# A change to a kernel

A Trainium2 kernel in raw Bass. Each change is traced through the code before it is run; then its result is given, and at the end why.

## The inputs

From the reference program:

~~~python
kernel_name = 'mk_cond_resid_d4_seqx_r8_055f47'
~~~

The reference program's inputs, by name, type and shape:

~~~text
x: float32 [8, 128, 512]
itok_B_2_6: int32 [8]
itok_B_1_7: int32 [8]
itok_B_0_23: int32 [8]
itok_Bx16_0_63: int32 [8, 16]
itok_B_207_1644: int32 [8]
L0_cond_W_gate: float32 [1376, 512]
L0_cond_W_up: float32 [1376, 512]
L0_cond_W_down: float32 [512, 1376]
L0_cond_A_gate: float32 [1, 16, 16, 512]
L0_cond_B_gate: float32 [1, 16, 1376, 16]
L0_cond_A_up: float32 [1, 16, 16, 512]
L0_cond_B_up: float32 [1, 16, 1376, 16]
L0_cond_A_down: float32 [1, 16, 16, 1376]
L0_cond_B_down: float32 [1, 16, 512, 16]
L1_cond_weight: float32 [512, 512]
L1_cond_bias: float32 [512]
L1_cond_lora_a_weights: float32 [8, 16, 512]
L1_cond_lora_b_weights: float32 [8, 512, 16]
L1_cond_scaling_factors: float32 [8]
L2_cond_W: float32 [512, 512]
L2_cond_b: float32 [512]
L2_cond_lora_As: float32 [32, 512, 16]
L2_cond_lora_Bs: float32 [32, 16, 512]
L3_cond_Wq: float32 [4096, 512]
L3_cond_Wk: float32 [1024, 512]
L3_cond_Wv: float32 [1024, 512]
L3_cond_Wo: float32 [512, 4096]
L3_cond_q_norm_w: float32 [128]
L3_cond_k_norm_w: float32 [128]
L3_cond_k_cache: float32 [64, 32, 8, 128]
L3_cond_v_cache: float32 [64, 32, 8, 128]
~~~

## The kernel

This version passes the check below. Parts that the changes do not touch are left out, as marked.

~~~python
from collections import namedtuple
from contextlib import ExitStack
import numpy as np
import concourse.bass as bass
from concourse import mybir
F32 = mybir.dt.float32
F32R = mybir.dt.float32r
I32 = mybir.dt.int32
F16 = mybir.dt.float16
ALU = mybir.AluOpType
ACT = mybir.ActivationFunctionType
AX = mybir.AxisListType
P = 128
B, S, H = 8, 128, 512
KT = H // P
R = 16
# ... lines 17 to 20 left out
BLK = 4
NT = B * S
TB = BLK * S
D, HQ, HK = 128, 32, 8
REP = HQ // HK
PAGES, PSIZE, NPP = 64, 32, 16
L = NPP * PSIZE
LT = L // P
NK = L + S
JT = NK // P
G = 2
NPAIR = HK // G
HP = G * REP
# ... lines 34 to 39 left out
FIRST = 1
# ... lines 41 to 43 left out
NCHUNK = 3 * KT + HP
PASSES = ((0, 0), (0, 1), (1, 0))
HALF = REP // 2
LIFT = 15.0 * float(np.log(2.0))
class Count:
    def __init__(self, sem, base=0):
        self.sem, self.base, self.n = sem, base, 0
# ... lines 51 to 53 left out
    def value(self, back=0):
        return self.base + (self.n - back)
def build_program(nc, a):
# ... lines 57 to 61 left out
    with ctx:
        def sem(name):
            return ctx.enter_context(nc.semaphore(name))
        def tensor(scope, name, shape, dt=F32):
            return scope.enter_context(nc.sbuf_tensor(name, shape, dt))
        bank = [ctx.enter_context(nc.psum_tensor(f"bank{i}", [P, 512], F32)) for i in range(2)]
        wide = [ctx.enter_context(nc.psum_tensor(f"wide{i}", [P, 1024], F32)) for i in range(2)]
        tail = [ctx.enter_context(nc.psum_tensor(f"tail{i}", [P, 512], F32)) for i in range(2)]
# ... lines 70 to 219 left out
        m_free = [sem(f"tokens_copied{i}") for i in range(2)]
# ... lines 221 to 248 left out
        with nc.Block() as block:
            @block.sync
            def _(sp):
# ... lines 252 to 266 left out
                own = adapter_of(0, R)
# ... lines 268 to 287 left out
                own = adapter_of(1, 8)
# ... lines 289 to 294 left out
                own = adapter_of(2, 32)
# ... lines 296 to 343 left out
            def _(pool):
                prepare, low_weights, number_keys, split_keys, clear_bias, run_attention = attention.gpsimd(pool)
# ... lines 346 to 556 left out
            def _(act_e):
                ac = nc.scalar
# ... lines 559 to 585 left out
                def high_silu(j):
                    for c in range(2):
# ... lines 588 to 590 left out
                        ac.activation(silu[:, c, :], gate_up_place(j, c, 0), ACT.Silu).then_inc(s_si, 1)
                def high_t():
                    for c in range(2):
                        for w in range(2):
                            act_e.wait_ge(s_tm, 2 * c + w + 1)
                            ac.copy(t_hl[:, w, half(c)], tm[:, w, :]).then_inc(s_thi, 1)
                def high_rows(i, dst):
                    act_e.wait_ge(s_rraw[i], 32)
                    ac.copy(dst[:, :, 0, :], rows_raw[:, :, :]).then_inc(s_rhi, 1)
                    ac.copy(dst[4 * R:8 * R, :, 1, :], rows_raw[4 * R:8 * R, :, :]).then_inc(s_rhi, 1)
                def high_down(j):
# ... lines 602 to 606 left out
                    ac.copy(wd_hl(j)[:, 0, :], w_raw[:, wd_slot(j), :]).then_inc(s_wdhi, 1)
                def high_act(n):
# ... lines 609 to 614 left out
                    ac.copy(act_hl[:, n % 2, 0, :], act[:, j, half(c)]).then_inc(s_acthi, 1)
# ... lines 616 to 622 left out
                def high_w12(i, dst):
                    act_e.wait_ge(s_w12[i], 16)
                    act_e.wait_ge(s_d, 2 * FT if i else FT + 6)
                    ac.copy(dst[:, 0], w_raw[:, :, :]).then_inc(s_w12hi, 1)
                def high_tail(stage):
# ... lines 628 to 630 left out
                    ac.copy(th[0:4 * R, stage % 2, 0, :], tm[0:4 * R, stage % 2, :]).then_inc(s_thih, 1)
                    ac.copy(th[:, stage % 2, 1, :], tm[:, stage % 2, :]).then_inc(s_thih, 1)
                def updated(stage):
                    c = stage % 2
                    for h in range(KT):
# ... lines 636 to 638 left out
                        ac.copy(x_half(0, h, c), in_samples(xT[:, h, half(c)])).then_inc(s_xh, 1)
                act_e.wait_ge(s_wr[0], 16)
                ac.copy(wT[:, 0, 0, 0, :, :], w_gu[:, 0, 0]).then_inc(s_whi0, 1)
                high_x(0)
                act_e.wait_ge(s_wup, 16)
                ac.copy(wT[:, 0, 1, 0, :, :], w_gu[:, 0, 1]).then_inc(s_whi0, 1)
# ... lines 645 to 716 left out
                def token(i):
                    act_e.wait_ge(m_full[0], i // 2 + 1)
                    ac.copy(x_tok[:, i, :], token_place(i)).then_inc(m_free[0], 1)
# ... lines 720 to 723 left out
            def _(dve):
                step = Count(s_dve)
                v = nc.vector
                def then(ins):
                    step.inc(ins)
                    dve.wait_ge(s_dve, step.value())
                def low_x0(c):
                    for k in range(KT):
                        dve.wait_ge(s_xhi0, c * KT + k + 1)
                        v.tensor_tensor(x_half(1, k, c), in_samples(xT[:, k, half(c)]), x_half(0, k, c), ALU.subtract).then_inc(s_xlo0, 1)
                def low_gate_up(j):
                    dve.wait_ge(s_whi0, 2 * j + 2)
                    v.tensor_tensor(wT[:, j % 2, :, 1, :, :], w_gu[:, j % 2], wT[:, j % 2, :, 0, :, :], ALU.subtract).then_inc(s_wlo0, 2)
                def low_first(w):
                    dve.wait_ge(s_whi0, w + 1)
                    v.tensor_tensor(wT[:, 0, w, 1, :, :], w_gu[:, 0, w], wT[:, 0, w, 0, :, :], ALU.subtract).then_inc(s_wlo0, 1)
                def low_b(n):
# ... lines 741 to 744 left out
                    v.tensor_tensor(b_hl[i][6 * R:8 * R, q, :], b_raw[i][6 * R:8 * R, q, :],
                                    flat(act_hl[6 * R:8 * R, n % 2], "i n")[:, 0:width], ALU.subtract).then_inc(s_blo, 1)
# ... lines 747 to 753 left out
                def low_t(c, w):
                    dve.wait_ge(s_thi, 2 * c + w + 1)
                    v.tensor_tensor(t_hl[2 * R:2 * 2 * R, w, half(c)], tm[2 * R:2 * 2 * R, w, :], t_hl[2 * R:2 * 2 * R, w, half(c)],
                                    ALU.subtract).then_inc(s_tlo, 1)
# ... lines 758 to 761 left out
                def low_down(j):
                    dve.wait_ge(s_wdhi, j + 1)
                    v.tensor_tensor(wd_hl(j)[:, 1, :], w_raw[:, wd_slot(j), :], wd_hl(j)[:, 0, :], ALU.subtract).then_inc(s_wdlo, 1)
                def low_act(n):
                    c, j = divmod(n, FT)
                    dve.wait_ge(s_acthi, n + 1)
                    v.tensor_tensor(act_hl[:, n % 2, 1, :], act[:, j, half(c)], act_hl[:, n % 2, 0, :], ALU.subtract).then_inc(s_actlo, 1)
                def low_rows(i, dst):
                    dve.wait_ge(s_rhi, 2 * i + 2)
                    v.tensor_tensor(dst[0:4 * R, :, 1, :], rows_raw[0:4 * R, :, :], dst[0:4 * R, :, 0, :], ALU.subtract).then_inc(s_rlo, 1)
                def low_a12(i, dst):
                    for c in range(2):
                        dve.wait_ge(s_a12hi, 2 * i + c + 1)
                        parts = [dst[:, c, :, p * BLK * R:(p + 1) * BLK * R].rearrange("p k (s r) -> p k s r", s=BLK) for p in range(2)]
                        v.tensor_tensor(parts[1], a12_raw[i][:, c * BLK:(c + 1) * BLK].rearrange("p s k r -> p k s r"), parts[0],
                                        ALU.subtract).then_inc(s_a12lo, 1)
                def low_w12(i, dst):
                    dve.wait_ge(s_w12hi, i + 1)
                    v.tensor_tensor(dst[:, 1], w_raw[:, :, :], dst[:, 0], ALU.subtract).then_inc(s_w12lo, 1)
# ... lines 781 to 788 left out
                def low_tail(stage):
                    c = stage % 2
                    dve.wait_ge(s_thih, 2 * stage + 2)
                    v.tensor_tensor(th[4 * R:8 * R, c, 0, :], tm[0:4 * R, c, :], th[0:4 * R, c, 0, :], ALU.subtract).then_inc(s_tloh, 1)
                def update(stage, bias, quarters=range(KT)):
                    c = stage % 2
                    for h in quarters:
                        dve.wait_ge(s_grp, stage * KT + h + 1)
                        if bias is None:
                            ins = v.tensor_tensor(xT[:, h, half(c)], quarter(stage, h), xT[:, h, half(c)], ALU.add)
                        else:
                            ins = v.scalar_tensor_tensor(xT[:, h, half(c)], quarter(stage, h), bias[:, h:h + 1], xT[:, h, half(c)], ALU.add, ALU.add)
                        ins.then_inc(s_x1, 1)
                def low_x(stage):
                    c = stage % 2
                    for h in range(KT):
                        dve.wait_ge(s_xh, stage * KT + h + 1)
                        v.tensor_tensor(x_half(1, h, c), in_samples(xT[:, h, half(c)]), x_half(0, h, c), ALU.subtract).then_inc(s_xl, 1)
# ... lines 807 to 840 left out
                angle, turned = trig_out[:, 0, :, :], trig_out[:, 1, :, :]
# ... lines 842 to 846 left out
                def reduced(i, shift):
# ... lines 848 to 858 left out
                    if i:
                        v.tensor_scalar(turned[:, 0, 0:1], pos[:, 0:1], 0.0, None, ALU.mult).then_inc(s_trig, 1)
# ... lines 861 to 872 left out
                def token(i):
                    dve.wait_ge(m_full[1], i // 2 + 1)
                    v.tensor_copy(x_tok[:, i, :], token_place(i)).then_inc(m_free[1], 1)
# ... lines 876 to 899 left out
                for j in range(FT):
# ... lines 901 to 906 left out
                    if j == 4:
                        for c in range(2):
                            dve.wait_ge(s_adhi, c + 1)
                            hi, lo = (ad_hl[:, :, c, i * BLK * R:(i + 1) * BLK * R].rearrange("p j (s r) -> p j s r", s=BLK) for i in range(2))
                            v.tensor_tensor(lo, ad_raw[:, c * BLK:(c + 1) * BLK, :].rearrange("p s (j r) -> p j s r", r=R), hi,
                                            ALU.subtract).then_inc(s_adlo, 1)
# ... lines 913 to 971 left out
                def low_quarter(h):
                    dve.wait_ge(s_xh, 5 * KT + h + 1)
                    v.tensor_tensor(x_half(1, h, 1), in_samples(xT[:, h, half(1)]), x_half(0, h, 1), ALU.subtract).then_inc(s_xl, 1)
# ... lines 975 to 979 left out
def build_attention(nc, a, tensor, sem, bank, wide, tail, ident, seq_f, table, prime, ss, var, rs, nt, mx, nm, den, rden, rden_rows, q_scale,
# ... lines 981 to 995 left out
    raw0, raw = (place(o, n, [P, REP, NK]) for n, o in (("first_raw", 135168), ("raw", 45056)))
    parts0, parts = ([place(o + i * 5120, f"{n}{i}", [P, 2, HALF, NK], F16) for i in range(2)] for n, o in (("first_parts", 45056), ("parts", 135168)))
    turned0 = place(82944, "turned0", [P, 2, HALF * JT, S], F16)
    turned = [[turned0[:, 0], turned0[:, 1]], [place(o, f"turned1_{i}", [P, HALF * JT, S], F16)[:, :, :] for i, o in enumerate((183296, 205824))]]
    spread = place(135168, "spread", [P, G, REP * S])
    k_raw = place(155648, "k_raw", [P, NPP, G, PSIZE])
    xTb = place(159744, "xTb", [P, 2, KT, S], F32R)
    bias = place(168960, "bias", [P, NK])
    kT = place(172032, "kT", [P, G, NK], F32R)
    kT_low = place(177152, "kT_low", [P, G, NK], F32R)
    qk = place(182272, "qk", [P, G, D])
# ... lines 1007 to 1019 left out
    s_k = sem("cached_keys_loaded")
# ... lines 1021 to 1023 left out
    s_khi = sem("cached_keys_high_part_ready")
# ... lines 1025 to 1034 left out
    s_kc = sem("new_keys_copied")
# ... lines 1036 to 1038 left out
    s_sfull = sem("scores_full")
# ... lines 1040 to 1047 left out
    s_o = sem("values_copied")
    s_y = sem("out_share_full")
    s_yadd = sem("out_share_copied")
    s_out = sem("out_share_stored")
    s_last = sem("last_out_loaded")
    s_lastadd = sem("last_share_added")
    s_laststored = sem("last_out_stored")
    s_ohi = sem("values_high_part_copied")
# ... lines 1056 to 1062 stand in the diff
    s_seen = sem("probs_seen_by_sync")
    c_full = [sem(f"chunk_full{i}") for i in range(2)]
    c_free = [sem(f"chunk_free{i}") for i in range(2)]
    FRONT, BACK = (3, 3), (1, 0)
    NHIGH = 3
# ... lines 1068 to 1076 left out
    def chunks_done(pair, count):
        return pair * NCHUNK + count
    def uses(slot):
        return len(range(slot, NCHUNK, NRING))
# ... lines 1081 to 1084 left out
    EARLY = {"next": ((), (0, 1), (2,), (), (3,), (4,), (5,)), "out": ((), (), (12,), (), (13, 14), (15,), ()), None: ((),) * 7}
    def late(extra, h):
        if extra == "next":
# ... lines 1088 to 1095 left out
    def turns(eng, turn):
# ... lines 1097 to 1100 left out
        for pair in range(NPAIR):
# ... lines 1102 to 1107 left out
            turn(pair, B - 1, before(pair * B + B - 1), True, True, True, "next" if more else None, True, more)
# ... lines 1109 to 1112 left out
    def gpsimd(pool):
# ... lines 1114 to 1116 left out
        def prepare():
            for i, primed in enumerate((s_vs, s_pv, s_carry, c_free[0], c_free[1], t_free[0], t_free[1],
                                        s_sfree, s_o, s_yadd, s_rope, s_klo)):
                nc.gpsimd.memset(prime[:, i:i + 1], 0.0).then_inc(primed, FIRST)
            nc.gpsimd.memset(prime[:, 17:18], 0.0).then_inc(s_sfull, HP)
# ... lines 1122 to 1124 left out
        def number_keys():
            nc.gpsimd.iota(key_no[:, :], [[1, L]], base=0, channel_multiplier=0,
                           allow_small_or_imprecise_dtypes=True).then_inc(s_keyno, 1)
        def clear_bias():
            nc.gpsimd.memset(bias[:, L:NK], 0.0).then_inc(s_keyno, 1)
        CARRIES = 8
        NCARRY = CARRIES * B
# ... lines 1132 to 1144 stand in the diff
            for i in range(first, end):
                pool.wait_ge(s_whi, chunks_done(pair, i + 1))
                nc.gpsimd.tensor_tensor(weight_place(i, 1), w_ring[i % NRING][:, :], weight_place(i, 0), ALU.subtract).then_inc(s_wlo, 1)
        def share_room(u, stored):
# ... lines 1149 to 1151 left out
        def add_share(u, b, n):
            pool.wait_ge(s_yadd, u + 1 + FIRST)
            carry(n)
            nc.gpsimd.dma_start(out[bass.ds(b, 1)].rearrange("o p h -> (o p) h"), y[:, :], accum_op=ALU.add).then_inc(s_out, 16)
        def split_values(u, n, high_too):
            if high_too:
                pool.wait_ge(s_vnew, u + 1)
                pool.wait_ge(s_v, u * (16 * NPP) + 16 * NPP)
                pool.wait_ge(s_pv, u * G + FIRST)
                carry(n)
                nc.gpsimd.tensor_copy(vt[0][:, :, :], v_raw[:, :, :]).then_inc(s_vhi, 1)
                pool.wait_ge(s_vhi, u + 1)
            else:
# ... lines 1165 to 1179 stand in the diff
                pool.wait_ge(s_th[0], u + 1)
                pool.wait_ge(s_tl, u * 2 + 1)
            carry(n)
            nc.gpsimd.tensor_copy(prT[1][:, k * HALF:(k + 1) * HALF].rearrange("p h j q -> p (h j) q"), turned[k][1]).then_inc(s_tl, 1)
        def turn(pair, b, n, share, then_x, extra=None, rest_low=None, left=()):
            u = unit(pair, b)
            own = chunk_pair(pair, extra)
            first_turn = extra and share is None
            if then_x is not None:
                pool.wait_ge(s_q1, u + 1)
                carry(n)
                if first_turn:
                    pool.wait_ge(s_xs[0], 16 * BLK)
                load_x(then_x)
                n = n + 1
            if extra == "next":
                pool.wait_ge(s_rope, u * G + 1 + FIRST)
                low_weights(own, 0, 2)
            if share is not None:
                add_share(u - 2, share, n)
# ... lines 1200 to 1206 stand in the diff
            if extra == "next":
                low_weights(own, 2, 6)
            elif extra == "out" and not first_turn:
                low_weights(own, 3 * KT, 4 * KT)
            if first_turn:
                pool.wait_ge(s_grp, 6 * KT)
                clear_bias()
            share_room(u, share is not None)
            if first_turn:
# ... lines 1216 to 1218 left out
                pool.wait_ge(s_step, u * NSTEP + MASKED)
                low_weights(own, 3 * KT, 3 * KT + 2)
                for i in range(2):
                    pool.wait_ge(m_full[i], B // 2)
# ... lines 1223 to 1252 stand in the diff
            turn(0, 1, 7, None, 2, left=LEFT)
            BEGUN = 14
            with pool.Fori(0, NPAIR - 1) as pair:
                with pool.Fori(0, B - 3) as b:
                    turn(pair, b + 2, pair * NCARRY + b * CARRIES + BEGUN, b, b + 3)
                turn(pair, B - 1, pair * NCARRY + (BEGUN + CARRIES * (B - 3)), B - 3, 0, "next")
# ... lines 1259 to 1267 left out
        return prepare, low_weights, number_keys, split_keys, clear_bias, run
    def sync(sp):
        def pages_of(site, b):
            held = [sp.alloc_register(f"page{site}_{j}") for j in range(NPP)]
            sp.load(held, table[0:1, bass.ds(b, 1), :].rearrange("p b j -> p (b j)"))
            return [sp.snap(r, donate=True, min_val=0, max_val=PAGES - 1) for r in held]
        def load_keys(pair, b, pages):
            sp.wait_ge(s_klo, unit(pair, b) + FIRST)
            for j, page in enumerate(pages):
                sp.dma_start(k_raw[:, j, :, :].rearrange("p g s -> p (g s)"),
                             k_pages[bass.ds(page * NPAIR + pair, 1)].rearrange("o d n -> (o d) n")).then_inc(s_k, 16)
        def load_rope(pair, b):
            sp.wait_ge(s_rope, unit(pair, b) * G + FIRST)
            sp.dma_start(rope[:, :, :].rearrange("p i d -> p (i d)"),
                         rope_scratch[bass.ds(b, 1)].rearrange("o p n -> (o p) n")).then_inc(s_ropel, 16)
        def load_values(pair, b, pages):
            sp.wait_ge(s_vs, unit(pair, b) + FIRST)
            for j, page in enumerate(pages):
                i = j % (P // PSIZE)
                sp.dma_start(v_raw[i * PSIZE:(i + 1) * PSIZE, j // (P // PSIZE), :],
                             v_pages[bass.ds(page * NPAIR + pair, 1)].rearrange("o s n -> (o s) n")).then_inc(s_v, 16)
        def load_weights(pair, first, end):
            for i in range(first, end):
                if not isinstance(pair, int) or i >= NRING:
                    sp.wait_ge(s_wlo, room(pair, i))
                chunk = a["pair_weights"][pair * NCHUNK + i] if isinstance(pair, int) else a["pair_weights"][bass.ds(pair * NCHUNK + i, 1)].rearrange("o p n -> (o p) n")
# ... lines 1294 to 1310 stand in the diff
            load_rope(pair, b)
            turn_probs(unit(pair, b) - 1)
            load_values(pair, b, pages)
        def run():
            with sp.Fori(0, NPAIR - 1) as pair:
# ... lines 1316 to 1330 left out
                load_weights(pair + 1, 4 * KT, NCHUNK)
# ... lines 1332 to 1342 left out
    def tensor_engine(pe, rest):
        def turn(pair, b, before, front, back, share, extra, projected, ahead):
            n, u, w = unit(pair, b), unit(pair, b - 1), unit(pair, b - 2)
            full = [Count(c, before[i]) for i, c in enumerate(c_full)]
            def begin(i):
                pe.wait_ge(c_free[i], full[i].value() + FIRST)
            first_turn = isinstance(b, int) and b == 0
# ... lines 1350 to 1378 left out
            def probs_wide(g, w):
                pe.wait_ge(s_exp, u * HP + HP)
                pe.wait_ge(t_free[w], u + FIRST)
# ... lines 1382 to 1390 left out
            def values(g, w):
                pe.wait_ge(s_phi, u * 3 + w + 1)
                sums(g, (2 * w, 2 * w + 1), (0, 1), 0)
                pe.wait_ge(t_free[w], u + 1 + FIRST)
# ... lines 1395 to 1400 left out
            def score(h):
                if h < 2:
                    pe.wait_ge(t_free[h], n + FIRST)
                    pe.wait_ge(s_sfree, n * HP + FIRST)
                else:
                    pe.wait_ge(s_sfree, n * HP + (h - 1) + FIRST)
# ... lines 1407 to 1413 left out
                last.then_inc(s_sfull, 1)
# ... lines 1415 to 1430 left out
            def output(place, of, h0, m):
                g = h0 // REP
                if g:
                    pe.wait_ge(s_ohi, of * G + g + 1)
                else:
                    pe.wait_ge(s_o, of * G + 1 + FIRST)
                for o_part, w_parts in ((0, (0, 1)), (1, (0,))):
                    if g and o_part:
                        pe.wait_ge(s_o, of * G + g + 1 + FIRST)
# ... lines 1440 to 1444 left out
            if share:
                pe.wait_ge(s_wlo, chunks_done(pair, 0) if isinstance(b, int) and b < 2 else chunks_done(pair, NCHUNK))
# ... lines 1447 to 1457 left out
            if back:
                for k in range(2):
                    pe.wait_ge(s_th[k], u + 1)
                pe.wait_ge(s_vs, u + 1 + FIRST)
                pe.wait_ge(s_o, u * G + FIRST)
# ... lines 1463 to 1469 left out
            if front:
                if not back:
                    rest.fourth_quarter()
                pe.wait_ge(s_rope, n * G + 2 + FIRST)
# ... lines 1474 to 1483 left out
            if back:
                pe.wait_ge(s_yadd, u + FIRST)
# ... lines 1486 to 1491 left out
            if front:
                begin(0)
                pe.wait_ge(s_klo, n + 1 + FIRST)
                if not back:
                    for i in range(2):
                        pe.wait_ge(m_free[i], BLK // 2)
                    pe.wait_ge(s_x1, 5 * KT + 2)
                for h in range(HP):
                    if h == REP:
                        pe.wait_ge(c_free[1], rotated + FIRST)
# ... lines 1502 to 1506 left out
                if not back:
                    for i in range(2):
                        pe.wait_ge(m_free[i], B // 2)
        turns(pe, turn)
    def scalar(act):
        ac = nc.scalar
        def high_weights(pair, i):
            act.wait_ge(s_wl[i % NRING], loaded(pair, i))
            ac.copy(weight_place(i, 0), w_ring[i % NRING][:, :]).then_inc(s_whi, 1)
        def turn(pair, b, before, front, back, share, extra, projected, ahead, rest):
# ... lines 1517 to 1521 left out
            def squares(i, h0, m, first=None):
                for h in range(m):
                    head = bank[i][:, h * D:(h + 1) * D]
                    if m == G:
                        to = head
                    else:
                        to = (wide[0][:, i * H:(i + 1) * H] if back else first_squares[:, i, :])[:, h * D:(h + 1) * D]
                    last = ac.activation(to, head, ACT.Square, accum_out=ss[:, h0 + h:h0 + h + 1])
                    if h == 0 and first:
                        last.then_inc(first, 1)
                last.then_inc(c_free[i], 1)
            def high(bank_no, nth, dst, src):
                act.wait_ge(c_full[bank_no], before[bank_no] + nth)
                ac.copy(dst, src).then_inc(s_high, 1)
            def high_probs(w):
                act.wait_ge(t_full[w], u + 1)
                if not front:
                    act.wait_ge(s_ph, 1)
                ac.copy(prT[0][:, :, 2 * w:2 * w + 2, :].rearrange("p h j q -> p j h q"),
# ... lines 1541 to 1547 stand in the diff
            def copy_values(g):
                act.wait_ge(s_norm, u * G + g + 1)
# ... lines 1550 to 1555 stand in the diff
                act.wait_ge(s_pv, n * G + FIRST)
                ac.copy(vt[0][:, :, :], v_raw[:, :, :]).then_inc(s_vhi, 1)
            def exponential(h):
                act.wait_ge(s_nm, n * HP + h + 1)
                scores = probs(h)
                ac.activation(scores, scores, ACT.Exp, bias=nm[:, h:h + 1], scale=q_scale[:, 0, head(h)],
                              accum_out=den[:, h:h + 1]).then_inc(s_exp, 1)
            def early(place):
                for i in EARLY[extra if back else None][place]:
# ... lines 1565 to 1567 left out
                    high_weights(chunk_pair(pair, extra), i)
            def store_shares():
                act.wait_ge(s_rden, u * 2 + 2)
                for i in range(P // BLOCK):
                    act.dma_start(share_scratch[:, i * BLOCK:(i + 1) * BLOCK], rden_rows[i * BLOCK:i * BLOCK + HP, :]).then_inc(s_den, 16)
            def spread_shares():
                act.wait_ge(s_den, u * (16 * P // BLOCK) + 16 * P // BLOCK)
                act.wait_ge(s_turned[0][1], u * 16 + 16)
# ... lines 1576 to 1595 stand in the diff
                squares(1, 0, REP)
                early(0)
                arrive()
                squares(0, REP + G, REP, s_q1)
                if not back:
                    act.wait_ge(s_xs[0], 16 * BLK)
                    for i in range(3 * KT, 4 * KT):
                        high_weights(pair, i)
            if back:
# ... lines 1605 to 1610 stand in the diff
                ac.copy(y[:, :], tail[1][:, :]).then_inc(s_yadd, 1)
            if back:
                spread_shares()
            early(2)
            if front:
                high(1, 2, qT[:, 0, :], bank[1][:, :])
                early(3)
                high(0, 3, kT[:, :, L:NK], bank[0][:, 0:G * S].rearrange("p (g c) -> p g c", g=G))
# ... lines 1619 to 1622 left out
            if front:
                high(1, 3, qT[:, 1, :], bank[1][:, :])
            if back:
                high_probs(1)
                act.wait_ge(c_full[0], before[0] + (4 if front else 1))
                ac.copy(prT[0][:, :, JT - 1, :], bank[0][:, :].rearrange("p (h q) -> p h q", h=REP)).then_inc(s_phi, 1)
                copy_values(0)
            early(6)
            if front and back and extra:
                high_values()
            if back and not front:
# ... lines 1634 to 1636 left out
            if front:
                for h in range(HP):
                    for i in late(extra, h):
                        high_weights(chunk_pair(pair, extra), i)
                    exponential(h)
                    if back and h == 0:
                        copy_values(1)
                    if not back and h in (1, 3):
# ... lines 1645 to 1651 stand in the diff
                act.wait_ge(s_xs[1], 16 * (BLK - 2))
        def first_rope():
            ac.copy(rope[:, :, :], rope_all[:, 0].rearrange("p i j d -> p (i j) d")).then_inc(s_ropel, 16)
        def run(rest):
            turns(act, lambda *args: turn(*args, rest))
        return high_weights, first_rope, run
    def vector(dve, rest):
        v = nc.vector
        half = D // 2
        def turn(pair, b, before, front, back, share, extra, projected, ahead):
# ... lines 1662 to 1664 left out
            def then(ins):
                at.inc(ins)
                dve.wait_ge(s_step, at.value())
# ... lines 1668 to 1675 left out
            def root_begin():
                dve.wait_ge(c_free[0], before[0] + 2 + FIRST)
                then(v.tensor_scalar(var[:, :], ss[:, :], 1.0 / D, EPS, ALU.mult, ALU.add))
                then(v.tensor_scalar(rs[:, :].bitcast(I32), var[:, :].bitcast(I32), -0.5, float(0x5F3759DF), ALU.mult, ALU.add))
            def newton(to):
# ... lines 1681 to 1683 left out
                then(v.scalar_tensor_tensor(to, t_, 1.5, y_, ALU.add, ALU.mult))
            def scales():
                v.tensor_scalar(q_scale[:, 0, :], root, SCALE, None, ALU.mult)
                then(v.tensor_scalar(q_scale[:, 1, :], root, -SCALE, None, ALU.mult))
            def rotate(h0, m0, kinds):
                for k0, m, kind, q in kinds:
                    o, s = ra[:, k0:k0 + m, :], spare[:, k0 - h0:k0 - h0 + m, :]
                    cos_w, sin_w = (rope[:, 2 * kind + i:2 * kind + i + 1, :] for i in range(2))
                    v.tensor_tensor(o, q, cos_w.to_broadcast([P, m, D]), ALU.mult)
                    v.tensor_tensor(s[:, :, 0:half], q[:, :, half:D], sin_w[:, :, 0:half].to_broadcast([P, m, half]), ALU.mult)
                    last = v.tensor_tensor(s[:, :, half:D], q[:, :, 0:half], sin_w[:, :, half:D].to_broadcast([P, m, half]), ALU.mult)
                    if k0 == 0:
                        last.then_inc(s_q0, 1)
                then(last)
                return v.tensor_tensor(ra[:, h0:h0 + m0, :], ra[:, h0:h0 + m0, :], spare[:, 0:m0, :], ALU.add)
            keys_in_psum = tail[0][:, 0:G * D].rearrange("p (h d) -> p h d", d=D)
            first_q, second_q = (bank[i][:, :].rearrange("p (h d) -> p h d", d=D) for i in (1, 0))
            def low_probs(w):
                if not front:
                    dve.wait_ge(s_pv, u * G + 1 + FIRST)
                dve.wait_ge(s_phi, u * 3 + w + 1)
                low, high_part = (t[:, :, 2 * w:2 * w + 2, :].rearrange("p h j q -> p j h q") for t in (prT[1], prT[0]))
                v.tensor_tensor(low, wide[w][:, :].rearrange("p (j h q) -> p j h q", j=2, h=REP), high_part, ALU.subtract).then_inc(t_free[w], 1)
            def low_new():
# ... lines 1708 to 1717 stand in the diff
                dve.wait_ge(s_high, n * NHIGH + nth)
                v.tensor_tensor(dst, src, high_part, ALU.subtract).then_inc(c_free[i], 1)
            def mask_max(h):
                dve.wait_ge(s_sfull, n * HP + h + 1 + HP)
                v.memset(tick[:, 0:1], 0.0)
                scores = wide[h % 2][:, :].rearrange("p (c k) -> p c k", c=2)[:, :, 0:NK // 2]
                masked = pr[h - REP][:, :] if h >= REP else (raw if back else raw0)[:, h, :]
                v.tensor_tensor_reduce(halves(masked), scores, halves(bias[:, :]), 1.0, -3.0e38, ALU.add, ALU.max,
                                       mx[:, h:h + 1]).then_inc(s_sfree, 1)
                dve.wait_ge(s_sfree, n * HP + h + 1 + FIRST)
                v.tensor_scalar(nm[:, h:h + 1], mx[:, h:h + 1], q_scale[:, 1, head(h)], LIFT, ALU.mult, ALU.add).then_inc(s_nm, 1)
            def mask_keys():
                then(v.tensor_scalar(bias[:, 0:L], key_no[:, :], seq_f[:, bass.ds(b, 1)], NEG, ALU.is_ge, ALU.mult))
            def shares():
                dve.wait_ge(s_exp, u * HP + HP)
                v.reciprocal(rden[:, 0:HP], den[:, :]).then_inc(s_rden, 1)
                dve.wait_ge(s_rden, u * 2 + 1)
                v.transpose(rden_rows[:, :], rden[:, :]).then_inc(s_rden, 1)
            def normalise(g):
                dve.wait_ge(s_pv, u * G + g + 1 + FIRST)
                dve.wait_ge(s_spread, u * 16 + 16)
                v.tensor_tensor(tail[g][:, :], tail[g][:, :], spread[:, g, :], ALU.mult).then_inc(s_norm, 1)
            def low_values(g):
                dve.wait_ge(s_ohi, u * G + g + 1)
                v.tensor_tensor(oT[:, g, 1, :], tail[g][:, :], oT[:, g, 0, :], ALU.subtract).then_inc(s_o, 1)
            if front:
# ... lines 1744 to 1750 stand in the diff
                dve.wait_ge(c_free[0], before[0] + 2 + FIRST)
                rotate(REP + G, REP, ((REP + G, REP, 0, second_q),)).then_inc(s_rope, 1)
            if front:
                root_begin()
                for to in (rs[:, :], rs[:, :], root):
                    newton(to)
# ... lines 1757 to 1759 left out
                if back:
                    rotate(REP + G, REP, ((REP + G, REP, 0, second_q),)).then_inc(s_rope, 1)
                low(1, 1, qT_low[:, 0, :], bank[1][:, :], qT[:, 0, :])
                if not back:
                    rest.update(2)
                low(2, 0, kT_low[:, :, L:NK], bank[0][:, 0:G * S].rearrange("p (g c) -> p g c", g=G), kT[:, :, L:NK])
# ... lines 1766 to 1772 left out
            if front:
                low(3, 1, qT_low[:, 1, :], bank[1][:, :], qT[:, 1, :])
            if back:
                low_probs(1)
                low_new()
                if front:
                    mask_keys()
                normalise(0)
                if not front:
# ... lines 1782 to 1787 left out
            if front:
                for h in range(HP):
# ... lines 1790 to 1793 left out
                        low_values(0)
                    if back and h == 3:
                        low_values(1)
                    if not back and h < 2:
# ... lines 1798 to 1805 stand in the diff
    return Attention(sync, gpsimd, tensor_engine, scalar, vector)
_NAMES = ["itok_B_2_6", "itok_B_1_7", "itok_B_0_23", "itok_Bx16_0_63", "itok_B_207_1644",
          "L1_cond_bias", "L1_cond_scaling_factors", "L2_cond_b",
          "L3_cond_q_norm_w",
          "L3_cond_k_norm_w"]
def laid_out(inputs):
# ... lines 1812 to 1830 left out
    for i, (first, end) in enumerate(B_TILES):
# ... lines 1832 to 1838 left out
    for pair in range(NPAIR):
        heads, group = slice(pair * HP * D, (pair + 1) * HP * D), slice(pair * G * D, (pair + 1) * G * D)
# ... lines 1841 to 1856 left out
~~~

## The check

Each version is built for the chip and then run in the instruction-level simulator with its race detector on. The run must end, and the outputs must be finite and agree with the reference within bounds. A version can fail by a data race, a semaphore race, a deadlock, NaN or inf, wrong values, a read of memory that it has not written, or a refusal by the build. The simulator fills memory that was never written with NaN and refuses most reads of bytes that still belong to an earlier tile.

## Change 1, to the kernel above

~~~diff
--- before.py
+++ after.py
@@ -1056,7 +1056,7 @@
     t_full = [sem(f"probs_transposed{i}") for i in range(2)]
     t_free = [sem(f"probs_copied{i}") for i in range(2)]
     s_half = sem("probs_first_part_ready")
-    s_rest = sem("probs_second_part_ready")
+    s_rest = [sem(f"probs_second_part_ready{k}") for k in range(2)]
     s_turned = [[sem(f"probs_part{i}_turned{k}") for i in range(2)] for k in range(2)]
     s_th = [sem(f"turned_probs_high_part_ready{k}") for k in range(2)]
     s_tl = sem("turned_probs_low_part_ready")
@@ -1132,13 +1132,17 @@
         def carry(n):
             pool.wait_ge(s_carry, n + FIRST)
             nc.gpsimd.tensor_tensor(tick[:, 2:3], tick[:, 1:2], tick[:, 1:2], ALU.add).then_inc(s_carry, 1)
-        def split_keys(u, n):
-            pool.wait_ge(s_k, u * (16 * NPP) + 16 * NPP)
-            pool.wait_ge(s_sfull, u * HP + HP)
-            carry(n)
+        def split_keys(u, n, high_too=True):
             cached = kT[:, :, 0:L].rearrange("p g (j s) -> p j g s", s=PSIZE)
-            nc.gpsimd.tensor_copy(cached, k_raw[:, :, :, :]).then_inc(s_khi, 1)
-            pool.wait_ge(s_khi, u + 1)
+            if high_too:
+                pool.wait_ge(s_k, u * (16 * NPP) + 16 * NPP)
+                pool.wait_ge(s_sfull, u * HP + HP)
+                carry(n)
+                nc.gpsimd.tensor_copy(cached, k_raw[:, :, :, :]).then_inc(s_khi, 1)
+                pool.wait_ge(s_khi, u + 1)
+            else:
+                pool.wait_ge(s_khi, u + 1)
+                carry(n)
             nc.gpsimd.tensor_tensor(kT_low[:, :, 0:L].rearrange("p g (j s) -> p j g s", s=PSIZE), k_raw[:, :, :, :], cached,
                                     ALU.subtract).then_inc(s_klo, 1)
         def low_weights(pair, first, end):
@@ -1165,15 +1169,15 @@
                 pool.wait_ge(s_vhi, u + 1)
                 carry(n)
             nc.gpsimd.tensor_tensor(vt[1][:, :, :], v_raw[:, :, :], vt[0][:, :, :], ALU.subtract).then_inc(s_vs, 1)
-        def halve(u, n, k, first_turn, rest_too):
+        def halve(u, n, k, first_turn):
             pool.wait_ge(s_exp, u * HP + HALF * (k + 1))
             carry(n)
             src, dst = (raw0, parts0) if first_turn else (raw, parts)
-            heads = src[:, k * HALF:(k + 1) * HALF, :]
-            nc.gpsimd.tensor_copy(dst[k][:, 0], heads).then_inc(s_half, 1)
-            if rest_too:
-                pool.wait_ge(s_half, u * 2 + k + 1)
-                nc.gpsimd.tensor_tensor(dst[k][:, 1], heads, dst[k][:, 0], ALU.subtract).then_inc(s_rest, HALF)
+            nc.gpsimd.tensor_copy(dst[k][:, 0], src[:, k * HALF:(k + 1) * HALF, :]).then_inc(s_half, 1)
+        def make_rest(u, k, first_turn):
+            pool.wait_ge(s_half, u * 2 + k + 1)
+            src, dst = (raw0, parts0) if first_turn else (raw, parts)
+            nc.gpsimd.tensor_tensor(dst[k][:, 1], src[:, k * HALF:(k + 1) * HALF, :], dst[k][:, 0], ALU.subtract).then_inc(s_rest[k], HALF)
         def low_turned(u, n, k):
             pool.wait_ge(s_turned[k][1], u * 16 + 16)
             if k:
@@ -1200,7 +1204,7 @@
                 n = n + 1
             if not first_turn:
                 pool.wait_ge(s_rope, u * G + G + FIRST)
-                split_keys(u, n)
+                split_keys(u, n, not extra)
                 n = n + 1
             if left:
                 low_weights(0, *left)
@@ -1223,30 +1227,32 @@
                 pool.wait_ge(s_xlast, 16 * (B // 4))
                 split_values(u, n, True)
                 for k in range(2):
-                    halve(u, n + 1 + k, k, True, False)
-                low_weights(own, 3 * KT + 2, 4 * KT)
+                    halve(u, n + 1 + k, k, True)
+                make_rest(u, 0, True)
             else:
                 split_values(u, n, not extra)
                 if extra == "next":
                     low_weights(own, 6, 8)
                 elif extra == "out":
                     low_weights(own, 4 * KT, 4 * KT + 1)
-                halve(u, n + 1, 0, False, not extra)
+                halve(u, n + 1, 0, False)
+                if extra != "next":
+                    make_rest(u, 0, False)
                 if extra == "next":
-                    low_weights(own, 2 * KT, 2 * KT + 2)
+                    low_weights(own, 2 * KT, 3 * KT)
                 elif extra == "out":
-                    low_weights(own, 4 * KT + 1, 4 * KT + 3)
-                halve(u, n + 2, 1, False, not extra and then_x is not None)
-                if extra == "next":
-                    low_weights(own, 2 * KT + 2, 3 * KT)
-                elif extra == "out":
-                    low_weights(own, 4 * KT + 3, NCHUNK)
+                    low_weights(own, 4 * KT + 1, 4 * KT + 2)
+                halve(u, n + 2, 1, False)
+                if extra == "out":
+                    low_weights(own, 4 * KT + 2, NCHUNK)
+                elif not extra and then_x is not None:
+                    make_rest(u, 1, False)
             low_turned(u, n + 3, 0)
+            low_turned(u, n + 4, 1)
             if first_turn:
                 pool.wait_ge(s_init[1], 16 * BLK)
-                low_weights(own, 4 * KT, LEFT[0])
-            low_turned(u, n + 4, 1)
-        LEFT = (NCHUNK - 2, NCHUNK)
+                low_weights(own, 3 * KT + 2, LEFT[0])
+        LEFT = (4 * KT, NCHUNK)
         MASKED = NSTEP
         def run(rest_low):
             turn(0, 0, 1, None, 1, "out", rest_low)
@@ -1294,17 +1300,16 @@
                 sp.dma_start(w_ring[i % NRING][:, :], chunk).then_inc(s_wl[i % NRING], 16)
         def turn_probs(u, first_turn=False):
             src = parts0 if first_turn else parts
-            for k in range(2):
-                if k:
+            for k, i in ((0, 0), (1, 0), (0, 1), (1, 1)) if first_turn else ((0, 0), (0, 1), (1, 0), (1, 1)):
+                if (k, i) == (1, 0):
                     sp.wait_ge(s_sfull, u * HP + 2 * HP)
                     sp.sem_inc(s_seen, 1)
-                for i in range(2):
-                    if i:
-                        sp.wait_ge(s_rest, u * REP + HALF * (k + 1))
-                    else:
-                        sp.wait_ge(s_half, u * 2 + k + 1)
-                    sp.sem_inc(s_seen, 1)
-                    sp.dma_start_transpose(turned[k][i], src[k][:, i].rearrange("p h n -> p (h n)")).then_inc(s_turned[k][i], 16)
+                if i:
+                    sp.wait_ge(s_rest[k], u * HALF + HALF)
+                else:
+                    sp.wait_ge(s_half, u * 2 + k + 1)
+                sp.sem_inc(s_seen, 1)
+                sp.dma_start_transpose(turned[k][i], src[k][:, i].rearrange("p h n -> p (h n)")).then_inc(s_turned[k][i], 16)
         def load_unit(site, pair, b):
             pages = pages_of(site, b)
             load_keys(pair, b, pages)
@@ -1541,7 +1546,7 @@
                         wide[w][:, :].rearrange("p (j h q) -> p j h q", j=2, h=REP)).then_inc(s_phi, 1)
             def high_turned(of, k, swapped):
                 act.wait_ge(s_turned[k][0], of * 16 + 16)
-                act.wait_ge(s_rest, of * REP + HALF * (k + 1))
+                act.wait_ge(s_rest[k], of * HALF + HALF)
                 if swapped:
                     act.wait_ge(s_turned[k][1], 16)
                 ac.copy(prT[0][:, k * HALF:(k + 1) * HALF].rearrange("p h j q -> p (h j) q"), turned[k][0]).then_inc(s_th[k], 1)
@@ -1550,6 +1555,10 @@
                 ac.copy(oT[:, g, 0, :], tail[g][:, :]).then_inc(s_ohi, 1)
             def probs(h):
                 return pr[h - REP][:, :] if h >= REP else (raw if back else raw0)[:, h, :]
+            def high_keys():
+                act.wait_ge(s_k, n * (16 * NPP) + 16 * NPP)
+                act.wait_ge(s_sfull, n * HP + HP)
+                ac.copy(kT[:, :, 0:L].rearrange("p g (j s) -> p j g s", s=PSIZE), k_raw[:, :, :, :]).then_inc(s_khi, 1)
             def high_values():
                 act.wait_ge(s_vnew, n + 1)
                 act.wait_ge(s_v, n * (16 * NPP) + 16 * NPP)
@@ -1576,20 +1585,18 @@
                 act.dma_start(spread[:, :, :].rearrange("p g n -> p (g n)"),
                               share_scratch.rearrange("(o h) p -> o (h p)", o=1).to_broadcast([P, HP * P])).then_inc(s_spread, 16)
             keys_in_psum = tail[0][:, 0:G * D].rearrange("p (h d) -> p h d", d=D)
-            def new_keys_values(n):
+            def new_keys_values(n, to):
                 arrive()
                 act.wait_ge(s_vs, n + FIRST)
                 ac.copy(v_raw[:, LT, :], bank[0][:, G * D:2 * G * D]).then_inc(s_vnew, 1)
                 act.wait_ge(s_rope, n * G + FIRST)
-                if back:
-                    act.wait_ge(s_o, u * G + 1 + FIRST)
-                ac.copy(keys_in_psum if back else qk[:, :, :], bank[0][:, 0:G * D].rearrange("p (h d) -> p h d", d=D)).then_inc(s_kc, 1)
+                ac.copy(to, bank[0][:, 0:G * D].rearrange("p (h d) -> p h d", d=D)).then_inc(s_kc, 1)
                 act.wait_ge(s_kc, n + 1)
                 squares(0, REP, G)
             if projected:
                 full0.n += 1
             elif front:
-                new_keys_values(n)
+                new_keys_values(n, qk[:, :, :])
                 rest.token(2)
             if front:
                 act.wait_ge(s_q0, n + 1)
@@ -1605,6 +1612,8 @@
                 store_shares()
                 high_turned(u, 1, not share)
             early(1)
+            if front and back and extra:
+                high_keys()
             if share:
                 act.wait_ge(s_yfree, n)
                 act.wait_ge(s_y, w + 1)
@@ -1645,7 +1654,11 @@
                         rest.token(h + 3)
                     if ahead and h == (REP + 1 if back else HP - 1):
                         full0.n = (TURN if back else FRONT)[0]
-                        new_keys_values(n + 1)
+                        if back:
+                            act.wait_ge(s_o, u * G + 1 + FIRST)
+                        else:
+                            act.wait_ge(m_free[0], B // 2)
+                        new_keys_values(n + 1, keys_in_psum)
                 high_turned(n, 0, not back)
             if not back:
                 act.wait_ge(s_xlast, 16 * (B // 4))
@@ -1708,10 +1721,10 @@
                 dve.wait_ge(s_phi, u * 3 + 3)
                 v.tensor_tensor(prT[1][:, :, JT - 1, :], bank[0][:, :].rearrange("p (h q) -> p h q", h=REP), prT[0][:, :, JT - 1, :],
                                 ALU.subtract).then_inc(c_free[0], 1)
-            def rest_of(h):
-                dve.wait_ge(s_half, n * 2 + h // HALF + 1)
-                first, second = ((parts if back else parts0)[h // HALF][:, i, h % HALF, :] for i in range(2))
-                v.tensor_tensor(second, (raw if back else raw0)[:, h, :], first, ALU.subtract).then_inc(s_rest, 1)
+            def rest_of(h, of_first=False):
+                dve.wait_ge(s_half, (0 if of_first else n * 2) + h // HALF + 1)
+                first, second = ((parts0 if of_first else parts)[h // HALF][:, i, h % HALF, :] for i in range(2))
+                v.tensor_tensor(second, (raw0 if of_first else raw)[:, h, :], first, ALU.subtract).then_inc(s_rest[h // HALF], 1)
             def halves(t):
                 return t.rearrange("p (c k) -> p c k", c=2)
             def low(nth, i, dst, src, high_part):
@@ -1744,7 +1757,10 @@
                 arrive()
                 dve.wait_ge(s_ropel, n * 16 + 16)
                 dve.wait_ge(s_kc, n + 1)
-                then(rotate(0, REP + G, ((0, REP, 0, first_q), (REP, G, 1, keys_in_psum if share else qk[:, :, :]))))
+                then(rotate(0, REP + G, ((0, REP, 0, first_q), (REP, G, 1, keys_in_psum if back else qk[:, :, :]))))
+            if back and not share and front:
+                for h in range(HALF, REP):
+                    rest_of(h, True)
             if back:
                 shares()
             else:
@@ -1798,8 +1814,12 @@
                         rest.low_x(h)
                     if not back and h in (2, 4):
                         rest.token(h + 3)
-                for h in range(0 if extra or not back else REP if ahead else HALF, REP):
-                    rest_of(h)
+                    if extra == "next" and h == REP + 1:
+                        for i in range(HALF):
+                            rest_of(i)
+                if back and (extra or not ahead):
+                    for h in range(HALF, REP):
+                        rest_of(h)
                 assert at.n == NSTEP, at.n
         dve.wait_ge(s_keyno, 3)
         turns(dve, turn)
~~~

### Trace

1. Hunks in order.
   - `s_rest` becomes two semaphores.
   - `split_keys` gains `high_too` (kT, k_raw, s_khi).
   - `halve` loses its second part; `make_rest(u, k, first_turn)` takes it (parts/parts0, s_half, s_rest[k]).
   - The Pool turn reorders `low_weights`, `make_rest` and `low_turned`; `LEFT` becomes (16, 20).
   - `turn_probs` changes its order for the first unit.
   - `high_turned` waits on s_rest[k].
   - New `high_keys` on ScalarE.
   - `new_keys_values(n, to)`: unit 1's keys go to tail[0], not qk.
   - `rest_of` gains `of_first`; the first rotate reads `keys_in_psum if back`.
   - VectorE gains `rest_of(h, True)` in turn (0,1) and `rest_of(0..1)` at h = 5 of "next", and its tail loop shrinks.

2. Does each unit give each s_rest[k] exactly HALF = 2?
   - Unit 0: Pool `make_rest(u, 0, True)` adds 2 to k=0. VectorE h = 2, 3 in turn (0,1) adds 2 to k=1, and the condition `back and not share and front` picks that turn. The tail loop requires `back`, so turn (0,0) adds nothing.
   - Middle unit (extra None, then_x given): Pool adds 2 and 2; VectorE's condition `extra or not ahead` is false.
   - "next": Pool adds none. VectorE adds 2 at h = REP + 1 and 2 in the tail.
   - "out" with back: Pool k=0, VectorE k=1.
   - Last unit: Pool k=0 because extra is not "next", VectorE k=1 because not ahead.
   Waits at `u * HALF + HALF` are 2, 4, 6 and match.

3. Could s_rest[1] >= 2 be met by unit 1's increment? Pool's `make_rest(1, 1, False)` waits s_half 4, behind s_exp 12. Exp 3 of unit 1 needs `mask_max(3)`, which VectorE reaches after its two unit-0 subtractions. A mid-run handover has the same shape, so the counts are ordered.

4. Overlays. raw and parts0 share 45056..55296; raw0 and parts share 135168..145408; spread takes 135168..139264.
   - parts0[1][:,1] (52736..55296) is now written in turn (0,1), and it is raw head 3. `mask_max(3)` of unit 1 writes there after s_sfull. PE issues those scores after `pe.wait_ge(s_th[k], u + 1)` for both k. ScalarE's s_th copies of unit 0 wait `s_turned[k][1]` at 16, since swapped is true for both calls. All four transposes have then landed.
   - raw0 heads 2 and 3 are read by `rest_of(h, True)`. The next writer printed is Pool's `halve` k=1 of unit 1, behind s_exp 12.
   - raw0 heads 0 and 1 are read by `make_rest(0, 0, True)`. `spread_shares` waits s_turned[0][1] at 16, whose transpose waited s_rest[0].

5. Does the late unit-0 second part hang the first turns? SP now issues (0,0), (1,0), (0,1), (1,1). ScalarE's `high_turned(0, 0, True)` needs (0,1), which needs s_rest[0] = 2 from Pool after s_exp 4. It does not need VectorE's part. (1,1) waits for VectorE in turn (0,1), after the first rotate. That rotate needs s_kc 2 (end of ScalarE's turn 0), s_ropel 32 and q projections from PE. PE's s_th wait appears after the left-out lines 1447 to 1457; if those hold the projection, nothing here needs (1,1). ScalarE's `high_turned(0, 1)` follows `store_shares`, which needs `shares()`, and VectorE runs that after rest_of. No circle is printed.

6. Pool in turn 0 now does chunks 14 and 15 after `low_turned(u, n + 4, 1)`, so they follow VectorE's `rest_of(h, True)` in turn (0,1). Who needs s_wlo 15 earlier? SP's `room(pair, i)` for chunk 18 or 19 would, if NRING were about 4 or 5. ScalarE's `late("out", h)` would then block in turn 0 if it took those chunks. NRING, `room`, `late` and the pair-0 loads are left out, so this remains an open hang risk. PE's own weight wait in turn (0,1) is `chunks_done(pair, 0)`, and the full count is required only from b = 2. Chunks 16 to 19 are then subtracted by LEFT in turn (0,1), so all 20 are covered: 12, 13, then 14..15, then 16..19.

7. Other chunk coverage. "next": 0..1, 2..5, 6..7, 8..11. "out" with back: 12..15, 16, 17, 18..19. All are in order. In "next", halve k=1 now follows chunk 11 instead of chunk 9. SP would hang only if its load of 10 or 11 stood behind the (1,0) transpose; that placement is left out.

8. VectorE at h = 5 of "next" waits s_half n*2+1. Pool needs `split_values`, chunks 6 and 7, and s_exp 2. Exponentials 0 and 1 are already supplied by `mask_max` 0 and 1. Chunk 7's high part must come before ScalarE blocks on exponential 6, and `late` is not printed. The wait follows `mask_max` of an h far beyond 1, so the score chain itself is free.
   Before parts[0] is written, spread must be read. `copy_values(1)` at h = 0 waits s_norm for g = 1, so exp 1 follows both normalises.

9. `high_keys`. It waits s_k for all 16 pages and s_sfull `n * HP + HP`, which with the primed HP means all scores of n-1. kT is free then. Pool's `else` waits s_khi u+1, then `carry(n)` once, so the s_carry count is unchanged. SP reloads k_raw only after s_klo, hence after both readers. Increments of s_khi alternate between engines but each follows the previous unit's scores, so no wait is ambiguous. The operand is a 4-D SBUF pattern, dim 0 the partitions, with an F32R output of the kind ScalarE already writes to kT.
   Does it delay the y copy into a circle? Pool's `add_share` waits s_yadd, after `high_keys` on ScalarE. `high_keys` needs only SP's load_keys, which waits the previous unit's s_klo. It closes on the printed lines.

10. Keys of unit 1 in tail[0]. ScalarE writes them at h = 7 of turn 0, after `m_free[0]` reaches 4. Its own token(6) was issued at h = 3, so it does not wait on itself. The position of token_place is not printed, but the guard is explicit. The reader is VectorE's first rotate with `keys_in_psum if back`, after s_kc 2; turn 0 still reads qk. PE next writes tail[0] for unit 0's values, and the primed `s_o` wait (1) gives no protection. The s_th[1] wait does: it needs s_rest[1] = 2, which VectorE gives after `then(rotate(...))`. The bank is thus ordered between the engines, as the Trainium skill's PSUM page asks of any two engines on one bank.

11. The extra semaphore adds one toward the 256 that the Trainium skill's overview gives per core; the total is not printed.

12. Weighing. No fault is met on printed lines. The riskiest new access is tail[0] in turns (0,0) and (0,1), closed by `m_free[0]` before the write and by s_rest[1] through s_th[1] before PE's overwrite. The remaining danger is a hang through weight-ring room after chunks 14 and 15 moved behind `low_turned`, or through `late` in "next". The forecast is a pass, with deadlock as the main alternative.

Verdict before the run: it passes the check (chance of passing: 68 in 100).

### Result

The version passed the check. It also gave the right result on a Trainium2 chip.

## Why change 1 passed

A near version failed with a semaphore race:

~~~text
SemaphoreRace: SP (I-592) waits for semaphore $241 probs_second_part_ready >= 2, which can be met by Pool (I-2050) (incremented it to 2) and also by DVE (I-10586) (incremented it to 3), DVE (I-10588) (incremented it to 4): on hardware the wait may pass after either.
~~~

From that version to this one:

~~~diff
--- before.py
+++ after.py
@@ -1057,5 +1057,5 @@
     t_free = [sem(f"probs_copied{i}") for i in range(2)]
     s_half = sem("probs_first_part_ready")
-    s_rest = sem("probs_second_part_ready")
+    s_rest = [sem(f"probs_second_part_ready{k}") for k in range(2)]
     s_turned = [[sem(f"probs_part{i}_turned{k}") for i in range(2)] for k in range(2)]
     s_th = [sem(f"turned_probs_high_part_ready{k}") for k in range(2)]
@@ -1178,5 +1178,5 @@
             pool.wait_ge(s_half, u * 2 + k + 1)
             src, dst = (raw0, parts0) if first_turn else (raw, parts)
-            nc.gpsimd.tensor_tensor(dst[k][:, 1], src[:, k * HALF:(k + 1) * HALF, :], dst[k][:, 0], ALU.subtract).then_inc(s_rest, HALF)
+            nc.gpsimd.tensor_tensor(dst[k][:, 1], src[:, k * HALF:(k + 1) * HALF, :], dst[k][:, 0], ALU.subtract).then_inc(s_rest[k], HALF)
         def low_turned(u, n, k):
             pool.wait_ge(s_turned[k][1], u * 16 + 16)
@@ -1306,5 +1306,5 @@
                     sp.sem_inc(s_seen, 1)
                 if i:
-                    sp.wait_ge(s_rest, u * REP + HALF * (k + 1))
+                    sp.wait_ge(s_rest[k], u * HALF + HALF)
                 else:
                     sp.wait_ge(s_half, u * 2 + k + 1)
@@ -1547,5 +1547,5 @@
             def high_turned(of, k, swapped):
                 act.wait_ge(s_turned[k][0], of * 16 + 16)
-                act.wait_ge(s_rest, of * REP + HALF * (k + 1))
+                act.wait_ge(s_rest[k], of * HALF + HALF)
                 if swapped:
                     act.wait_ge(s_turned[k][1], 16)
@@ -1725,5 +1725,5 @@
                 dve.wait_ge(s_half, (0 if of_first else n * 2) + h // HALF + 1)
                 first, second = ((parts0 if of_first else parts)[h // HALF][:, i, h % HALF, :] for i in range(2))
-                v.tensor_tensor(second, (raw0 if of_first else raw)[:, h, :], first, ALU.subtract).then_inc(s_rest, 1)
+                v.tensor_tensor(second, (raw0 if of_first else raw)[:, h, :], first, ALU.subtract).then_inc(s_rest[h // HALF], 1)
             def halves(t):
                 return t.rearrange("p (c k) -> p c k", c=2)
~~~

The easiest place to break is unit 0's second parts, which two engines now make. Pool's `make_rest(u, 0, True)` adds HALF = 2 for k = 0. VectorE's `rest_of(h, True)` at h = 2 and 3 adds 1 + 1 for k = 1, gated by `s_half` at 2. Pool issues both `halve` calls before `make_rest`, so `s_half` can reach 2 before Pool's subtraction is done. Nothing printed orders VectorE's pair behind it.

With one `s_rest`, SP's unit-0 wait is 0 * REP + HALF = 2. The near run names it: "probs_second_part_ready >= 2" met by Pool (to 2) or by DVE (to 3 and 4). VectorE's two alone would also make 2 and release the transpose of parts0[0]'s second half too early (likely; that order was not run).

`sp.wait_ge(s_rest[k], u * HALF + HALF)`, with increments on `s_rest[k]` and `s_rest[h // HALF]`, leaves unit 0's k = 0 wait to Pool's increment and its k = 1 wait to VectorE's pair. The next unit's increments to index 1 come behind exponentials that follow VectorE's pair. The deciding rule is that one wait must not be satisfiable by an increment that it does not count and that is ordered neither after the wait nor after the increments it counts; the message names the two engines that can meet this wait, Pool and DVE, and the code shows which calls make the increments.

The trace in hindsight. Steps 2 and 3 carried the forecast: they recount to 2 per k per unit and rule out unit 1's increment for index 1. Neither asks what one shared semaphore would have allowed, VectorE's k = 1 pair meeting the k = 0 wait, so the reason for the split was not named.

Step 9 is false in "needs only SP's load_keys": `high_keys` also waits `act.wait_ge(s_sfull, n * HP + HP)`, the scores of n-1, as the step itself says earlier.

Step 6 is false in "PE's own weight wait in turn (0,1) is `chunks_done(pair, 0)`": that wait stands under `if share:`, and turn (0,1) has no share (Pool calls it with `None`), so PE does not reach it there. The step's point survives, since the full count is still first required at b = 2.

Step 3's "same shape" for later handovers was asserted, not traced. Steps 5 to 8 rested partly on left-out lines (projection, NRING, `room`, `late`, load placement); the pass settles those hang doubts, and the chip run gave the right result. Step 11's total stays unprinted, but the build accepted it.

To carry over. When part of a job moves from one engine to another while both count on one semaphore, check each wait's value against every mix that includes increments ordered neither after the wait nor after the increments it counts, not only against the final total.
